# Attention output projection moved to fp16 high/low parts: weight split in setup, split head outputs per pair, three-term matmuls and rescaled residual add

A Trainium2 kernel in raw Bass, reviewed for correctness before it was run.

## The reference

~~~python
import numpy as np
import jax
import jax.numpy as jnp
def _softmax(x, axis=-1):
    return jax.nn.softmax(x, axis=axis)
def _gelu(x):
    return jax.nn.gelu(x, approximate=True)
def _silu(x):
    return jax.nn.silu(x)
def _sigmoid(x):
    return jax.nn.sigmoid(x)
def _layernorm(x, axis=-1, eps=1e-05):
    m = jnp.mean(x, axis=axis, keepdims=True)
    v = jnp.var(x, axis=axis, keepdims=True)
    return (x - m) / jnp.sqrt(v + eps)
def _scatter_add(tgt, idx, src, axis=0):
    return tgt.at[idx].add(src)
def _segment_sum(src, seg, n):
    return jax.ops.segment_sum(src, seg, n)
kernel_name = 'mk_audio_tower_d1_tok_aud1d768_r4_af593a'
def setup_inputs(seed: int=0):
    np.random.seed(seed)
    _w = jnp.asarray
    def _rec_inputs():
        import jax
        import jax.numpy as jnp
        _rk = jax.random.key(seed)
        x = 8.9527e-05 + 1.00009 * jax.random.normal(jax.random.fold_in(_rk, 1), (4, 120000), jnp.float32)
        return x
    x = _rec_inputs()
    def _L0_tok_setup():
        import jax, jax.numpy as jnp
        import numpy as np
        from jax import lax
        CONV_LAYERS = [(128, 10, 5), (128, 3, 2), (128, 3, 2), (128, 3, 2), (128, 3, 2), (128, 2, 2)]
        NUM_GROUPS = 32
        EPS = 1e-05
        EMBED_DIM = 192
        def _block(x, cw, cb, gw, gb, stride):
            y = lax.conv_general_dilated(x, cw, (stride,), 'VALID', dimension_numbers=('NCH', 'OIH', 'NCH'))
            y = y + cb[None, :, None]
            B, C, T = y.shape
            yg = y.reshape(B, NUM_GROUPS, C // NUM_GROUPS * T)
            mu = yg.mean(axis=-1, keepdims=True)
            var = yg.var(axis=-1, keepdims=True)
            yn = ((yg - mu) * lax.rsqrt(var + EPS)).reshape(B, C, T)
            yn = yn * gw[None, :, None] + gb[None, :, None]
            return jax.nn.gelu(yn)
        def _forward(x, conv_params, pw, pb):
            h = x[:, None, :]
            for (cw, cb, gw, gb), (_, _, s) in zip(conv_params, CONV_LAYERS):
                h = _block(h, cw, cb, gw, gb, s)
            h = jnp.transpose(h, (0, 2, 1))
            return jnp.einsum('bfc,ec->bfe', h, pw) + pb
        key = jax.random.key(seed)
        ks = jax.random.split(key, 16)
        inp = {'x': jax.random.normal(ks[0], (2, 80000), dtype=jnp.float32)}
        in_c = 1
        for li, (oc, k, s) in enumerate(CONV_LAYERS):
            lim = 1.0 / np.sqrt(in_c * k)
            inp[f'cw{li}'] = jax.random.uniform(jax.random.fold_in(ks[1], li), (oc, in_c, k), jnp.float32, -lim, lim)
            inp[f'cb{li}'] = jax.random.uniform(jax.random.fold_in(ks[2], li), (oc,), jnp.float32, -lim, lim)
            inp[f'gw{li}'] = jnp.ones((oc,), jnp.float32)
            inp[f'gb{li}'] = jnp.zeros((oc,), jnp.float32)
            in_c = oc
        lim = 1.0 / np.sqrt(128)
        inp['pw'] = jax.random.uniform(ks[3], (EMBED_DIM, 128), jnp.float32, -lim, lim)
        inp['pb'] = jax.random.uniform(ks[4], (EMBED_DIM,), jnp.float32, -lim, lim)
        return inp
    _L0_tok_all = _L0_tok_setup()
    _L0_tok_in = {k: v for k, v in _L0_tok_all.items() if k in ('cw0', 'cb0', 'gw0', 'gb0', 'cw1', 'cb1', 'gw1', 'gb1', 'cw2', 'cb2', 'gw2', 'gb2', 'cw3', 'cb3', 'gw3', 'gb3', 'cw4', 'cb4', 'gw4', 'gb4', 'cw5', 'cb5', 'gw5', 'gb5', 'pw', 'pb')}
    del _L0_tok_all
    def _L0_attn_setup():
        import jax, jax.numpy as jnp
        import numpy as np
        D_HEAD = 64
        IGNORE = -100000.0
        key = jax.random.key(seed)
        ks = jax.random.split(key, 5)
        B, S, D, H, M = (2, 512, 192, 12, D_HEAD)
        scale = 0.05
        return {'x': jax.random.normal(ks[0], (B, S, D), jnp.float32), 'W_Q': jax.random.normal(ks[1], (H, D, M), jnp.float32) * scale, 'b_Q': jnp.zeros((H, M), jnp.float32), 'W_K': jax.random.normal(ks[2], (H, D, M), jnp.float32) * scale, 'b_K': jnp.zeros((H, M), jnp.float32), 'W_V': jax.random.normal(ks[3], (H, D, M), jnp.float32) * scale, 'b_V': jnp.zeros((H, M), jnp.float32), 'W_O': jax.random.normal(ks[4], (H, M, D), jnp.float32) * scale, 'b_O': jnp.zeros((D,), jnp.float32)}
    _L0_attn_all = _L0_attn_setup()
    _L0_attn_in = {k: v for k, v in _L0_attn_all.items() if k in ('W_Q', 'b_Q', 'W_K', 'b_K', 'W_V', 'b_V', 'W_O', 'b_O')}
    del _L0_attn_all
    def _L0_ffn_setup():
        import jax, jax.numpy as jnp
        import numpy as np
        B, S, D, E = (8, 256, 192, 8)
        F = 4 * D
        key = jax.random.key(seed)
        ks = jax.random.split(key, 5)
        scale = 0.02
        x = jax.random.normal(ks[0], (B, S, D), jnp.float32)
        gate_w = jax.random.normal(ks[1], (D, E), jnp.float32) * scale
        gate_b = jnp.zeros((E,), jnp.float32)
        w1 = jax.random.normal(ks[2], (E, D, F), jnp.float32) * scale
        b1 = jnp.zeros((E, F), jnp.float32)
        w2 = jax.random.normal(ks[3], (E, F, D), jnp.float32) * scale
        b2 = jnp.zeros((E, D), jnp.float32)
        return {'x': x, 'gate_w': gate_w, 'gate_b': gate_b, 'w1': w1, 'b1': b1, 'w2': w2, 'b2': b2}
    _L0_ffn_all = _L0_ffn_setup()
    _L0_ffn_in = {k: v for k, v in _L0_ffn_all.items() if k in ('gate_w', 'gate_b', 'w1', 'b1', 'w2', 'b2')}
    del _L0_ffn_all
    return {'x': x, 'L0_tok_cw0': _L0_tok_in['cw0'], 'L0_tok_cb0': _L0_tok_in['cb0'], 'L0_tok_gw0': _L0_tok_in['gw0'], 'L0_tok_gb0': _L0_tok_in['gb0'], 'L0_tok_cw1': _L0_tok_in['cw1'], 'L0_tok_cb1': _L0_tok_in['cb1'], 'L0_tok_gw1': _L0_tok_in['gw1'], 'L0_tok_gb1': _L0_tok_in['gb1'], 'L0_tok_cw2': _L0_tok_in['cw2'], 'L0_tok_cb2': _L0_tok_in['cb2'], 'L0_tok_gw2': _L0_tok_in['gw2'], 'L0_tok_gb2': _L0_tok_in['gb2'], 'L0_tok_cw3': _L0_tok_in['cw3'], 'L0_tok_cb3': _L0_tok_in['cb3'], 'L0_tok_gw3': _L0_tok_in['gw3'], 'L0_tok_gb3': _L0_tok_in['gb3'], 'L0_tok_cw4': _L0_tok_in['cw4'], 'L0_tok_cb4': _L0_tok_in['cb4'], 'L0_tok_gw4': _L0_tok_in['gw4'], 'L0_tok_gb4': _L0_tok_in['gb4'], 'L0_tok_cw5': _L0_tok_in['cw5'], 'L0_tok_cb5': _L0_tok_in['cb5'], 'L0_tok_gw5': _L0_tok_in['gw5'], 'L0_tok_gb5': _L0_tok_in['gb5'], 'L0_tok_pw': _L0_tok_in['pw'], 'L0_tok_pb': _L0_tok_in['pb'], 'L0_attn_W_Q': _L0_attn_in['W_Q'], 'L0_attn_b_Q': _L0_attn_in['b_Q'], 'L0_attn_W_K': _L0_attn_in['W_K'], 'L0_attn_b_K': _L0_attn_in['b_K'], 'L0_attn_W_V': _L0_attn_in['W_V'], 'L0_attn_b_V': _L0_attn_in['b_V'], 'L0_attn_W_O': _L0_attn_in['W_O'], 'L0_attn_b_O': _L0_attn_in['b_O'], 'L0_ffn_gate_w': _L0_ffn_in['gate_w'], 'L0_ffn_gate_b': _L0_ffn_in['gate_b'], 'L0_ffn_w1': _L0_ffn_in['w1'], 'L0_ffn_b1': _L0_ffn_in['b1'], 'L0_ffn_w2': _L0_ffn_in['w2'], 'L0_ffn_b2': _L0_ffn_in['b2']}
def reference(x, L0_tok_cw0, L0_tok_cb0, L0_tok_gw0, L0_tok_gb0, L0_tok_cw1, L0_tok_cb1, L0_tok_gw1, L0_tok_gb1, L0_tok_cw2, L0_tok_cb2, L0_tok_gw2, L0_tok_gb2, L0_tok_cw3, L0_tok_cb3, L0_tok_gw3, L0_tok_gb3, L0_tok_cw4, L0_tok_cb4, L0_tok_gw4, L0_tok_gb4, L0_tok_cw5, L0_tok_cb5, L0_tok_gw5, L0_tok_gb5, L0_tok_pw, L0_tok_pb, L0_attn_W_Q, L0_attn_b_Q, L0_attn_W_K, L0_attn_b_K, L0_attn_W_V, L0_attn_b_V, L0_attn_W_O, L0_attn_b_O, L0_ffn_gate_w, L0_ffn_gate_b, L0_ffn_w1, L0_ffn_b1, L0_ffn_w2, L0_ffn_b2):
    import jax
    import jax.numpy as jnp
    def _L0_tok_ref(x, cw0, cb0, gw0, gb0, cw1, cb1, gw1, gb1, cw2, cb2, gw2, gb2, cw3, cb3, gw3, gb3, cw4, cb4, gw4, gb4, cw5, cb5, gw5, gb5, pw, pb):
        import jax, jax.numpy as jnp
        import numpy as np
        from jax import lax
        CONV_LAYERS = [(128, 10, 5), (128, 3, 2), (128, 3, 2), (128, 3, 2), (128, 3, 2), (128, 2, 2)]
        NUM_GROUPS = 32
        EPS = 1e-05
        EMBED_DIM = 192
        def _block(x, cw, cb, gw, gb, stride):
            y = lax.conv_general_dilated(x, cw, (stride,), 'VALID', dimension_numbers=('NCH', 'OIH', 'NCH'))
            y = y + cb[None, :, None]
            B, C, T = y.shape
            yg = y.reshape(B, NUM_GROUPS, C // NUM_GROUPS * T)
            mu = yg.mean(axis=-1, keepdims=True)
            var = yg.var(axis=-1, keepdims=True)
            yn = ((yg - mu) * lax.rsqrt(var + EPS)).reshape(B, C, T)
            yn = yn * gw[None, :, None] + gb[None, :, None]
            return jax.nn.gelu(yn)
        def _forward(x, conv_params, pw, pb):
            h = x[:, None, :]
            for (cw, cb, gw, gb), (_, _, s) in zip(conv_params, CONV_LAYERS):
                h = _block(h, cw, cb, gw, gb, s)
            h = jnp.transpose(h, (0, 2, 1))
            return jnp.einsum('bfc,ec->bfe', h, pw) + pb
        conv_params = [(cw0, cb0, gw0, gb0), (cw1, cb1, gw1, gb1), (cw2, cb2, gw2, gb2), (cw3, cb3, gw3, gb3), (cw4, cb4, gw4, gb4), (cw5, cb5, gw5, gb5)]
        return _forward(x, conv_params, pw, pb)
    def _L0_attn_ref(x, W_Q, b_Q, W_K, b_K, W_V, b_V, W_O, b_O):
        import jax, jax.numpy as jnp
        import numpy as np
        D_HEAD = 64
        IGNORE = -100000.0
        q = jnp.einsum('bqd,hdm->bqhm', x, W_Q) + b_Q
        k = jnp.einsum('bkd,hdm->bkhm', x, W_K) + b_K
        v = jnp.einsum('bkd,hdm->bkhm', x, W_V) + b_V
        scores = jnp.einsum('bqhm,bkhm->bhqk', q, k) / jnp.sqrt(jnp.asarray(D_HEAD, q.dtype))
        S = x.shape[1]
        causal = jnp.arange(S)[:, None] >= jnp.arange(S)[None, :]
        scores = jnp.where(causal[None, None, :, :], scores, jnp.asarray(IGNORE, scores.dtype))
        pattern = jax.nn.softmax(scores, axis=-1)
        z = jnp.einsum('bhqk,bkhm->bqhm', pattern, v)
        attn_out = jnp.einsum('bqhm,hmd->bqd', z, W_O) + b_O
        return attn_out
    def _L0_ffn_ref(x, gate_w, gate_b, w1, b1, w2, b2):
        import jax, jax.numpy as jnp
        import numpy as np
        B, S, D, E = (8, 256, 192, 8)
        F = 4 * D
        orig_shape = x.shape
        xt = x.reshape(-1, x.shape[-1])
        gates = jax.nn.softmax(xt @ gate_w + gate_b, axis=-1)
        expert_idx = jnp.argmax(gates, axis=-1)
        out = jnp.zeros_like(xt)
        n_experts = w1.shape[0]
        for e in range(n_experts):
            h = jax.nn.gelu(xt @ w1[e] + b1[e], approximate=False)
            y = h @ w2[e] + b2[e]
            out = jnp.where((expert_idx == e)[:, None], y, out)
        return out.reshape(orig_shape)
    h = _L0_tok_ref(x, L0_tok_cw0, L0_tok_cb0, L0_tok_gw0, L0_tok_gb0, L0_tok_cw1, L0_tok_cb1, L0_tok_gw1, L0_tok_gb1, L0_tok_cw2, L0_tok_cb2, L0_tok_gw2, L0_tok_gb2, L0_tok_cw3, L0_tok_cb3, L0_tok_gw3, L0_tok_gb3, L0_tok_cw4, L0_tok_cb4, L0_tok_gw4, L0_tok_gb4, L0_tok_cw5, L0_tok_cb5, L0_tok_gw5, L0_tok_gb5, L0_tok_pw, L0_tok_pb)
    h = h + _L0_attn_ref(_layernorm(h, axis=-1), L0_attn_W_Q, L0_attn_b_Q, L0_attn_W_K, L0_attn_b_K, L0_attn_W_V, L0_attn_b_V, L0_attn_W_O, L0_attn_b_O)
    h = h + _L0_ffn_ref(_layernorm(h, axis=-1), L0_ffn_gate_w, L0_ffn_gate_b, L0_ffn_w1, L0_ffn_b1, L0_ffn_w2, L0_ffn_b2)
    return h
_drawn_inputs = setup_inputs
def setup_inputs(seed=0):
    import zlib
    import numpy as np
    out = dict(_drawn_inputs(seed))
    spreads = {'L0_tok_gw0': (1.0, 0.2),
     'L0_tok_gb0': (0.0, 0.1),
     'L0_tok_gw1': (1.0, 0.2),
     'L0_tok_gb1': (0.0, 0.1),
     'L0_tok_gw2': (1.0, 0.2),
     'L0_tok_gb2': (0.0, 0.1),
     'L0_tok_gw3': (1.0, 0.2),
     'L0_tok_gb3': (0.0, 0.1),
     'L0_tok_gw4': (1.0, 0.2),
     'L0_tok_gb4': (0.0, 0.1),
     'L0_tok_gw5': (1.0, 0.2),
     'L0_tok_gb5': (0.0, 0.1),
     'L0_attn_b_Q': (0.0, 0.729),
     'L0_attn_b_K': (0.0, 0.8),
     'L0_attn_b_V': (0.0, 0.1),
     'L0_attn_b_O': (0.0, 0.1),
     'L0_ffn_gate_b': (0.0, 0.1),
     'L0_ffn_b1': (0.0, 0.1),
     'L0_ffn_b2': (0.0, 0.1)}
    factors = {}
    for name, (base, spread) in spreads.items():
        noise = np.random.default_rng([zlib.crc32(name.encode()), seed]).standard_normal(out[name].shape)
        drawn = base * np.exp(spread * noise) if base else spread * noise
        out[name] = jnp.asarray(drawn.astype(out[name].dtype))
    for name, factor in factors.items():
        out[name] = (out[name] * factor).astype(out[name].dtype)
    return out
~~~

## The kernel before

This version passed the check below.

Parts that the change does not touch are left out, as marked.

~~~python
from contextlib import ExitStack
import numpy as np
import concourse.bass as bass
from concourse import mybir
BATCH, SAMPLES = 4, 120000
COLS, PITCH = 125, 126
ROWS = [192, 96, 48, 24, 12, 6]
CONV_LAYERS, CH, GROUP = 6, 128, 4
TAPS0, STRIDE0 = 10, 5
PER_COL = SAMPLES // COLS
SUB, NBLK = 6, 32
WIN = STRIDE0 * (SUB - 1) + TAPS0
WSCALE = 64.0
BLK_STEP = SUB * STRIDE0
D, HEADS, DH, EXPERTS, FF = 192, 12, 64, 8, 768
D1 = D - 128
PAIRS = HEADS // 2
TOK = ROWS[5] * COLS
SEQ = TOK - 1
TT = -(-TOK // 128)
LASTM = TOK - 128 * (TT - 1)
TILES = BATCH * TT
SLOT_TILES = (BATCH * SEQ + EXPERTS * 127) // 128
ROW = 2 * D + 1
NO_TOKEN = 1 << 20
EPS = 1e-5
SCALE = DH ** -0.5
MASKED = -1.0e5
ACT_ENGINE, DVE_ENGINE = "act", "dve"
LN_PARTS = TT // 2
EARLY_COLS = -(-256 // ROWS[5])
# ... lines 32 to 58 left out
PROBS = 3
Z_AT = TT * 128
TILE_ORDER = (0, 4, 1, 5, 2, 3)
STEPS = 2 * TT
# ... lines 63 to 95 left out
SETUP, TOWER, PAIR, LAST_PAIR, POST, MOE = range(6)
JOBS = {SETUP: setup_jobs(), TOWER: tower_jobs(), PAIR: pair_jobs(False), LAST_PAIR: pair_jobs(True),
# ... lines 98 to 103 left out
PHASES = (SETUP, TOWER, PAIR, LAST_PAIR, POST)
# ... lines 105 to 115 left out
RING = {f: ring_positions(f) for f in PHASES}
# ... lines 117 to 122 left out
NORM_CHUNKS = {1: [5, 4] + [8] * 10 + [7], 2: [5, 4] + [8] * 4 + [7], 3: [5, 4, 8, 7], 4: [6, 6], 5: [6]}
SPLITS = [(0, d) for d in range(24)] + [(l, c) for l in range(1, 5) for c in range(len(NORM_CHUNKS[l]))]
STAGES = 4
COUNTS = {
# ... lines 127 to 141 left out
    "w_split": (1, 1, 1, 0, 0),
    "w_step": (1, 1, 1, 0, 0),
    "ln_scaled": (0, LN_PARTS, 0, 0, 0),
    "xn_high": (0, LN_PARTS, 0, 0, 0),
    "q_split": (0, 1, 1, 0, 0),
    "q_high": (0, 0, 1, 0, 0),
    "k_high": (0, 0, 1, 0, 0),
    "parts_ready": (0, 1, 1, 0, 0),
    "head0_stacked": (0, 64, 64, 0, 0),
    "head1_stacked": (0, 64, 64, 0, 0),
    "smax_done": (0, 2, STEPS, STEPS - 2, 0),
    "rinv_ready": (0, 0, STEPS, STEPS, 0),
    "h1_ready": (0, 0, 0, 0, 1),
    "scratch_stored": (16, 0, 0, 0, 64),
    "dve_step": (14, 39, 0, 0, 16),
}
def split_unit_of(layer, row):
    if layer == 0:
        return (0, 3 * (row // 24) + 2)
    return (layer, next(c for c in range(len(NORM_CHUNKS[layer])) if row < sum(NORM_CHUNKS[layer][:c + 1])))
def at(sem, phase, k, b=None, pr=None):
    setup, *each = COUNTS[sem]
    tower, pair, last_pair, post = each
    before_last = tower + (PAIRS - 1) * pair
    if phase == SETUP:
# ... lines 167 to 190 left out
ACT_ORDER = {f: act_order(f) for f in PHASES}
# ... lines 192 to 212 left out
def audio_tower(nc, ins, out):
    fp32, fp16, bf16, i32 = mybir.dt.float32, mybir.dt.float16, mybir.dt.bfloat16, mybir.dt.int32
    ALU, ACT, AX = mybir.AluOpType, mybir.ActivationFunctionType, mybir.AxisListType
    h1_dram = nc.dram_tensor("h1_scratch", (TILES, 128, D), fp32, kind="Internal").ap()
    x2_dram = nc.dram_tensor("x2_scratch", (TILES, 128, D), fp32, kind="Internal").ap()
    slot_dram = nc.dram_tensor("slot_scratch", (SLOT_TILES * 128, ROW), fp32, kind="Internal").ap()
    ctx = ExitStack()
    with ctx:
        def sb(name, shape, dt=fp32):
            return ctx.enter_context(nc.sbuf_tensor(name, shape, dt))
        def sem(name):
            return ctx.enter_context(nc.semaphore(name))
# ... lines 225 to 235 left out
        tap_sums = sb("tap_sums", [TAPS0, TAPS0 + 1])
        quad = sb("quad", [CH, TAPS0])
        ones_col = sb("ones_col", [128, 1])
        wscale_col = sb("wscale_col", [128, 1])
        carry = sb("carry", [128, 2])
        pwt = sb("pwt", [CH, D])
        channel_par = sb("channel_par", [CH, 3, CONV_LAYERS])
        pb_b = sb("pb_b", [128, D])
        bo_b = sb("bo_b", [128, D])
        gate_b = sb("gate_b", [128, EXPERTS])
        gw0 = sb("gw0", [128, EXPERTS])
        gw1 = sb("gw1", [D1, EXPERTS])
        wo = sb("wo", [128, PAIRS, D])
        bqkv = sb("bqkv", [128, 3, PAIRS])
        wqkv0 = sb("wqkv0", [128, 3, 128])
        wqkv1 = sb("wqkv1", [128, 3, 128])
        w0_parts = sb("w0_parts", [128, 2, 3, 128], fp16)
        w1_high = sb("w1_high", [128, 3, 128], fp16)
        w1_low = sb("w1_low", [128, 3, 128], fp16)
        onehot = sb("onehot", [128, TILES, EXPERTS])
        prefer = sb("prefer", [128, EXPERTS])
        bn = sb("bn", [128, 49, 6])
        mv = sb("mv", [128, 2])
        ms = sb("ms", [128, 2])
        gm = sb("gm", [128, 2])
# ... lines 261 to 279 left out
        STAGE = 8 * PITCH
        ARENA = H0 + Y1 + STAGES * STAGE
# ... lines 282 to 295 left out
            cursor[0] += n
            return a
        h5t = take(TOK)
        h = take(TT * D).rearrange("p (t d) -> p t d", d=D)
        xn = take(TT * D).rearrange("p (t d) -> p t d", d=D)
        xn_parts = take(TT * D).bitcast(fp16).rearrange("p (t n) -> p t n", t=TT)
        xn_hi = xn_parts[:, :, 0:D]
        xn_lo = [xn_parts[:, :, 2 * D - 128:2 * D], xn_parts[:, :, D:D + D1]]
        xn_operand = [xn_parts[:, :, 0:128], xn_lo[0], xn_parts[:, :, 128:128 + 2 * D1]]
        xt_parts = take(3 * TOK // 2).bitcast(fp16).rearrange("p (a t) -> p a t", a=3)
        xnt0 = take(TT * 128)
        xnt1 = take(TT * 128)
        zt = take(PAIRS * TT * 128).rearrange("p (a t) -> p a t", a=PAIRS)
        heads_first = cursor[0]
        q_full, k_full = take(TOK), take(TOK)
        q_parts = take(TOK).bitcast(fp16).rearrange("p (a t) -> p a t", a=2)
        k_parts = take(TOK).bitcast(fp16).rearrange("p (a t) -> p a t", a=2)
        q_stack = take(TOK).bitcast(fp16).rearrange("p (h t) -> p h t", h=2)
        k_stack = take(2 * TOK).bitcast(fp16).rearrange("p (h a t) -> p h a t", h=2, a=2)
        vt = take(TT * 128).rearrange("p (t c) -> p t c", c=128)
        prob = [take(TT * 128) for _ in range(PROBS)]
        probt = [take(TT * 128).rearrange("p (t c) -> p t c", c=128) for _ in range(2)]
        z = take(TT * 128).rearrange("p (t c) -> p t c", c=128)
        attention_end = cursor[0]
        cursor[0] = 0
        cwn = [None] + [take((2 if l == 5 else 3) * CH) for l in range(1, CONV_LAYERS)]
        cw0pad = take(SUB * 3 * WIN // 2).bitcast(fp16).rearrange("p (m k) -> p m k", m=SUB)
        pwn = take(2 * CH).rearrange("p (a c) -> p a c", a=2)
        cursor[0] = ARENA - EXPERTS * (FF + PAIRS * D + D)
        assert cursor[0] >= attention_end
        w1b = take(EXPERTS * FF).rearrange("p (e f) -> p e f", e=EXPERTS)
        w2 = take(EXPERTS * PAIRS * D).rearrange("p (e c d) -> p e c d", e=EXPERTS, c=FF // 128)
        b2 = take(EXPERTS * D).rearrange("p (e d) -> p e d", e=EXPERTS)
        cursor[0] = 0
        rows_of_tokens = take(TILES * ROW).rearrange("p (t r) -> p t r", r=ROW)
        before = take(128)
        ones = take(128)
        rank = take(TILES * EXPERTS).rearrange("p (t e) -> p t e", e=EXPERTS)
        per_tile = take(TILES * EXPERTS)
        running = take(TILES * EXPERTS)
        segment = take(TILES * EXPERTS)
# ... lines 337 to 361 left out
        ps = ctx.enter_context(nc.psum_tensor("ps", [128, 8 * 512], fp32))
        def slot(n):
            return ps[:, (n % 4) * 1024:(n % 4 + 1) * 1024]
        def bank(n, i):
            return ps[:, (n % 4) * 1024 + 512 * i:(n % 4) * 1024 + 512 * i + 512]
        S = {name: sem(name) for name in COUNTS}
        consts_ready = sem("consts_ready")
        weights_loaded = sem("weights_loaded")
        params_loaded = sem("params_loaded")
        slots_cleared = sem("slots_cleared")
        pads_ready = sem("pads_ready")
        cw0_stacked = sem("cw0_stacked")
        q_bias_scaled = sem("q_bias_scaled")
        experts_loaded = sem("experts_loaded")
        tokens_loaded = [sem(f"tokens_loaded_{b}") for b in range(BATCH)]
        moe_consts = sem("moe_consts")
        slots_ready = sem("slots_ready")
        scattered = sem("scattered")
        xtile_loaded = [sem(f"xtile_loaded_{par}") for par in range(2)]
        rest_loaded = [sem(f"rest_loaded_{par}") for par in range(2)]
        scatter_begun = [sem(f"scatter_begun_{par}") for par in range(2)]
        out_scattered = [sem(f"out_scattered_{par}") for par in range(2)]
        rank_full = sem("rank_full")
        xt_full, hid_full, hidt_full, y_full = sem("xt_full"), sem("hid_full"), sem("hidt_full"), sem("y_full")
        xt_taken, hid_taken, y_taken = sem("xt_taken"), sem("hid_taken"), sem("y_taken")
        hidt_taken_dve, hidt_taken_act = sem("hidt_taken_dve"), sem("hidt_taken_act")
        N_CONSTS = 15
        N_MOE_CONSTS = 12
# ... lines 390 to 406 left out
        def _(sp):
            def load(dst, src, loaded=params_loaded):
                sp.dma_start(dst, src, allow_slow_non_contiguous=True).then_inc(loaded, 16)
                n_dmas[loaded] += 1
            def col(a):
# ... lines 412 to 464 left out
            def store_tokens(b):
                wait(sp, "h1_ready", POST, 1, b)
                for src, dst in ((h, h1_dram), (xn, x2_dram)):
                    full = dst[bass.ds(b * TT, TT - 1), :, :].rearrange("t p d -> p t d")
                    sp.dma_start(full, src[:, 0:TT - 1, :]).then_inc(S["scratch_stored"], 16)
                    last = dst[bass.ds(b * TT + TT - 1, 1), 0:LASTM, :].rearrange("t p d -> p t d")
                    sp.dma_start(last, src[0:LASTM, TT - 1:TT, :]).then_inc(S["scratch_stored"], 16)
            with sp.Fori(0, BATCH - 1) as b:
                stack_heads(TOWER, b)
# ... lines 474 to 496 left out
            for pr in range(PAIRS - 1):
# ... lines 498 to 500 left out
                load_experts(range(2 + 2 * pr, min(4 + 2 * pr, EXPERTS)))
            wait(sp, "ps_full", LAST_PAIR, len(JOBS[LAST_PAIR]), b)
            for e in range(EXPERTS):
                if e == EXPERTS // 2:
# ... lines 505 to 516 left out
            def load_x(i, par, first=False):
                j = i * 2 + par
                if not first:
                    sp.wait_ge(xt_full, j - 1)
                sp.dma_start(xtile[par], slot_dram[bass.ds(j * 128, 128), 0:D]).then_inc(xtile_loaded[par], 16)
            def load_rest(i, par, first=False):
                j = i * 2 + par
                if not first:
                    sp.wait_ge(out_scattered[par], i * 16)
                    sp.wait_ge(scatter_begun[par], i)
                sp.dma_start(rest[par], slot_dram[bass.ds(j * 128, 128), D:ROW]).then_inc(rest_loaded[par], 16)
            sp.wait_ge(scattered, 16 * TILES)
            for par in range(2):
# ... lines 530 to 546 left out
        def _(pool):
            steps = [0]
            def const(ins_, wait_last=True):
                steps[0] += 1
                ins_.then_inc(consts_ready, 1)
# ... lines 552 to 573 left out
            def load_samples(b):
                x = ins["x"][b:b + 1, :] if isinstance(b, int) else ins["x"][bass.ds(b, 1), :]
                rows = x.rearrange("a (p n) -> (a p) n", n=PER_COL)
                pool.dma_start(xa[0:COLS, 0:PER_COL], rows).then_inc(S["x_loaded"], 16)
                pool.dma_start(xa[0:COLS - 1, PER_COL:PER_COL + STRIDE0], rows[1:COLS, 0:STRIDE0]
                               ).then_inc(S["x_loaded"], 16)
# ... lines 580 to 675 left out
        def _(act):
# ... lines 677 to 758 left out
            with act.Fori(0, BATCH) as b:
                layer = 0
                for g, n, kind, args in jobs_of(TOWER):
                    if kind == "conv":
# ... lines 763 to 769 left out
                        a.activation(dst.rearrange("p (k n) -> p k n", k=len(cut)), src, ACT.Identity,
                                     scale=1.0 / WSCALE).then_inc(S["act_freed"], 1)
                    elif kind == "conv0":
                        j, i = args
# ... lines 774 to 783 left out
                        a.activation(stage[:, piece % STAGES, :].rearrange("p (m n) -> p m n", m=2), src,
                                     ACT.Gelu_apprx_tanh,
                                     bias=affine[:, 1:2], scale=affine[:, 0:1]).then_inc(S["act_freed"], 1)
                    elif kind in ("q", "k", "v", "s"):
                        attention_job(TOWER, g, n, kind, args, b)
# ... lines 789 to 808 left out
                for g, n, kind, args in jobs_of(POST):
                    wait(act, "ps_full", POST, n + 1, b)
                    a.activation(xnt1[0:D1, 0:TOK], slot(g)[0:D1, 0:TOK], ACT.Copy).then_inc(S["act_freed"], 1)
            def take_hidden(j, par):
                act.wait_ge(hid_full, j + 1)
# ... lines 814 to 827 left out
        def _(dve):
# ... lines 829 to 863 left out
            for n, (kind, args, who) in enumerate(JOBS[SETUP]):
# ... lines 865 to 871 left out
                v.scalar_tensor_tensor(out=cwt[l][:, 1, :, :], in0=src, scalar=WSCALE, in1=cwt[l][:, 0, :, :],
                                       op0=ALU.mult, op1=ALU.subtract).then_inc(S["dve_freed"], 1)
            def group_stats(layer, pieces, b):
                step(last_bn[0])
# ... lines 876 to 878 left out
                v.scalar_tensor_tensor(out=ms[:, 1:2], in0=ms[:, 0:1], scalar=ms[:, 0:1], in1=mv[:, 1:2],
                                       op0=ALU.mult, op1=ALU.add).then_inc(S["channel_stats"], 1)
            def group_affine(phase, layer, g, n, b=None):
                wait(dve, "ps_full", phase, n + 1, b)
                ins_ = v.tensor_copy(gm[:, :], bank(g, 0)[:, 0:2])
                ins_.then_inc(S["dve_freed"], 1)
                dve.wait_ge(S["dve_freed"], at("dve_freed", phase, freed(phase, DVE_ENGINE, n), b))
                step(v.scalar_tensor_tensor(out=tmp[:, 0:1], in0=gm[:, 0:1], scalar=gm[:, 0:1], in1=gm[:, 1:2],
                                            op0=ALU.mult, op1=ALU.subtract))
# ... lines 888 to 903 left out
            def token_vars(tiles):
# ... lines 905 to 910 left out
                some = slice(tiles[0], tiles[-1] + 1)
                v.tensor_scalar(lnv[:, some], lnmv[:, some, 1], EPS, None, ALU.add).then_inc(S["var_ready"], 1)
            def token_norms(tiles):
                for i in tiles:
# ... lines 915 to 918 left out
            def final_layernorm(meanwhile):
# ... lines 920 to 924 left out
                step(last)
                v.tensor_scalar(lnv[:, :], lnmv[:, :, 1], EPS, None, ALU.add).then_inc(S["var_ready"], 1)
                meanwhile()
                wait(dve, "rstd_ready", POST, 1, state["b"])
                token_norms(range(TT)).then_inc(S["xn_ready"], 1)
            def scaled_part(p, b):
                two = slice(2 * p, 2 * p + 2)
                wait(dve, "rstd_ready", TOWER, CONV_LAYERS + p, b)
                v.scalar_tensor_tensor(out=lnb[:, two], in0=lnmv[:, two, 0], scalar=-1.0, in1=lnr[:, two],
                                       op0=ALU.mult, op1=ALU.mult).then_inc(S["ln_scaled"], 1)
                step(token_norms((2 * p, 2 * p + 1)))
            def low_part(p, b):
                wait(dve, "xn_high", TOWER, p + 1, b)
                for cols, low in zip((slice(0, 128), slice(128, D)), xn_lo):
                    if p < LN_PARTS - 1:
                        two = slice(2 * p, 2 * p + 2)
                        last = v.tensor_tensor(low[:, two, :], xn[:, two, cols], xn_hi[:, two, cols], ALU.subtract)
                        continue
                    for i in (2 * p, 2 * p + 1):
                        m = tile_rows(i)
                        last = v.tensor_tensor(low[0:m, i, :], xn[0:m, i, cols], xn_hi[0:m, i, cols], ALU.subtract)
                return last
            def take_token_rows(g, part, in1, last_inc=True):
                if part == 0:
                    for k in range(2):
                        last = v.tensor_tensor(h[:, 2 * k:2 * k + 2, :],
                                               bank(g, k)[:, 0:2 * D].rearrange("p (t d) -> p t d", t=2),
                                               in1(2 * k, 2, 128), ALU.add)
                else:
                    v.tensor_tensor(h[:, 4, :], bank(g, 0)[:, 0:D], in1(4, 1, 128), ALU.add)
                    last = v.tensor_tensor(h[0:LASTM, 5, :], bank(g, 0)[0:LASTM, D:2 * D], in1(5, 1, LASTM),
                                           ALU.add)
                last.then_inc(S["dve_freed"], 1)
            def halo(layer, b):
                r = ROWS[layer] * PITCH
                high, low = hs[layer]
                v.tensor_copy(high[:, r:r + PITCH], high[:, 1:1 + PITCH])
                v.tensor_copy(low[:, r:r + PITCH], low[:, 1:1 + PITCH]).then_inc(S["halo_done"], 1)
            def split(unit, b):
                src, high, low = split_views(*unit)
                n = SPLITS.index(unit) + 1
                v.tensor_copy(high, src).then_inc(S["hi_done"], 1)
                dve.wait_ge(S["hi_done"], at("hi_done", TOWER, n, b))
                v.tensor_tensor(low, src, high, ALU.subtract).then_inc(S["lo_done"], 1)
            def wait_split(unit, b):
                wait(dve, "hi_done", TOWER, SPLITS.index(unit) + 1, b)
                wait(dve, "lo_done", TOWER, SPLITS.index(unit) + 1, b)
            def attention_job(phase, n, kind, args, b, pr=None):
# ... lines 973 to 985 left out
                elif kind == "pt":
                    (k,) = args
                    i = TILE_ORDER[k % TT]
                    m = tile_rows(i)
                    src = slot(g).rearrange("p (t c) -> p t c", c=128)
                    w = min(i + 1, 4)
                    v.tensor_copy(probt[k % 2][:, 0:w, 0:m], src[:, 0:w, 0:m]).then_inc(S["dve_freed"], 1)
                    wait(dve, "act_freed", phase, exp_done(phase, k), b, pr)
                    v.reciprocal(rinv[0:m, k:k + 1], rsum[0:m, k:k + 1]).then_inc(S["rinv_ready"], 1)
                else:
                    assert kind == "zt"
                    a = PAIRS - 1 if pr is None else pr
                    dst = zt[:, a, 0:TOK] if pr is None else zt[:, bass.ds(a, 1), 0:TOK].rearrange("p a t -> p (a t)")
                    bias = bqkv[:, 2, a:a + 1] if pr is None else bqkv[:, 2, bass.ds(a, 1)]
                    v.tensor_scalar(dst, slot(g)[:, 0:TOK], bias, None, ALU.add).then_inc(S["dve_freed"], 1)
            last_bn = [None]
            def split_samples(phase, b=None):
                wait(dve, "x_loaded", phase, 32 if phase == SETUP else 0, b)
                main = xa[:, 0:PER_COL].rearrange("p (n k) -> p n k", k=BLK_STEP)
                tail = xa[:, BLK_STEP:BLK_STEP + PER_COL].rearrange("p (n k) -> p n k", k=BLK_STEP)[:, :, 0:WIN - BLK_STEP]
                v.tensor_copy(xstack[:, :, 0:BLK_STEP], main)
                step(v.tensor_copy(xstack[:, :, BLK_STEP:WIN], tail))
                v.tensor_tensor(xstack[:, :, WIN:WIN + BLK_STEP], main, xstack[:, :, 0:BLK_STEP], ALU.subtract)
                v.tensor_tensor(xstack[:, :, WIN + BLK_STEP:2 * WIN], tail, xstack[:, :, BLK_STEP:WIN], ALU.subtract)
                v.tensor_copy(xstack[:, :, 2 * WIN:3 * WIN], xstack[:, :, 0:WIN]).then_inc(S["x_split"], 1)
            def samples_job(phase, n, b=None):
                kind, args, _ = JOBS[phase][n]
                g = slot_of(phase, n)
                if kind == "xt":
# ... lines 1015 to 1018 left out
                    dst = xt[:, half * i:half * i + half, :].rearrange("p (k n) c -> p k (n c)", k=2)
                    v.tensor_copy(dst, src).then_inc(S["dve_freed"], 1)
                elif kind in ("gram", "taps"):
                    wait(dve, "ps_full", phase, n + 1, b)
                    dst, m = (gram, WIN) if kind == "gram" else (tap_sums, TAPS0)
                    v.tensor_copy(dst[:, 0:m], bank(g, 0)[0:m, 0:m])
                    v.tensor_copy(dst[:, m:m + 1], bank(g, 1)[0:m, 0:1]).then_inc(S["dve_freed"], 1)
                elif kind == "chan":
                    wait(dve, "ps_full", phase, n + 1, b)
# ... lines 1028 to 1031 left out
                    v.tensor_tensor(quad[:, :], bank(g, 0)[:, 0:TAPS0], cw0n[:, :], ALU.mult
                                    ).then_inc(S["dve_freed"], 1)
                    dve.wait_ge(S["dve_freed"], at("dve_freed", phase, freed(phase, DVE_ENGINE, n), b))
                    step(v.reduce_sum(mv[:, 0:1], quad[:, :], AX.X))
                    step(v.scalar_tensor_tensor(out=tmp[:, 0:1], in0=ms[:, 0:1], scalar=2.0, in1=bias,
                                                op0=ALU.mult, op1=ALU.subtract))
                    step(v.tensor_tensor(tmp[:, 1:2], tmp[:, 0:1], bias, ALU.mult))
                    v.scalar_tensor_tensor(out=ms[:, 1:2], in0=mv[:, 0:1], scalar=1.0 / count,
                                           in1=tmp[:, 1:2], op0=ALU.mult, op1=ALU.add
                                           ).then_inc(S["channel_stats"], 1)
                else:
                    assert (kind, args) == ("group", (0,))
                    group_affine(phase, 0, g, n, b)
            split_samples(SETUP)
            dve.wait_ge(params_loaded, 16 * n_dmas[params_loaded])
            v.tensor_scalar(bqkv[:, 0, :], bqkv[:, 0, :], SCALE, None, ALU.mult).then_inc(q_bias_scaled, 1)
            for n, (kind, args, who) in enumerate(JOBS[SETUP]):
                if kind in ("xt", "gram", "taps", "chan", "group"):
                    samples_job(SETUP, n)
            leave()
            with dve.Fori(0, BATCH) as b:
                enter(TOWER, b)
                pieces = 0
                for n, (kind, args, who) in enumerate(JOBS[TOWER]):
                    g = n
                    if kind == "conv0":
                        wait(dve, "act_freed", TOWER, freed(TOWER, ACT_ENGINE, n), b)
                        split((0, 3 * args[0] + args[1]), b)
                    elif kind == "group":
                        (layer,) = args
                        group_stats(layer, pieces, b)
                        pieces = 0
# ... lines 1064 to 1089 left out
                    elif kind == "embed":
# ... lines 1091 to 1093 left out
                        if p < LN_PARTS - 1:
                            v.tensor_tensor(h[:, 2 * p:2 * p + 2, :], two,
                                            pb_b[:, :].unsqueeze(1).to_broadcast([128, 2, D]), ALU.add
                                            ).then_inc(S["dve_freed"], 1)
                        else:
                            v.tensor_tensor(h[:, TT - 2, :], two[:, 0, :], pb_b[:, :], ALU.add)
                            v.tensor_tensor(h[0:LASTM, TT - 1, :], two[0:LASTM, 1, :], pb_b[0:LASTM, :], ALU.add
                                            ).then_inc(S["dve_freed"], 1)
                        dve.wait_ge(S["dve_freed"], at("dve_freed", TOWER, freed(TOWER, DVE_ENGINE, n), b))
                        token_vars((2 * p, 2 * p + 1))
                        if p >= 1:
# ... lines 1105 to 1111 left out
                    elif kind == "xtr" and DVE_ENGINE in who:
                        wait(dve, "ps_full", TOWER, n + 1, b)
                        v.tensor_copy(xt_parts[:, args[0], :], bank(g, 0).bitcast(fp16)[:, 0:TOK]
                                      ).then_inc(S["dve_freed"], 1)
                    elif kind in ("q", "k", "s"):
                        attention_job(TOWER, n, kind, args, b)
# ... lines 1118 to 1132 left out
                    m = tile_rows(i)
                    last = v.tensor_tensor(h[0:m, i, :], h[0:m, i, :], bo_b[0:m, :], ALU.add)
                step(last)
                for n, (kind, args, who) in enumerate(JOBS[POST]):
                    g = slot_of(POST, n)
                    if DVE_ENGINE not in who or (kind, args) == ("xt", (0,)):
                        continue
                    if kind in ("xt", "gram", "taps", "chan", "group"):
                        samples_job(POST, n, b)
                        continue
                    wait(dve, "ps_full", POST, n + 1, b)
                    if kind == "wo":
                        take_token_rows(g, args[0], lambda i, k, m: h[0:m, i, :] if k == 1 else h[:, i:i + 2, :])
                        dve.wait_ge(S["dve_freed"], at("dve_freed", POST, freed(POST, DVE_ENGINE, n), b))
                        if args[0] == 0:
                            token_stats(range(4))
                        else:
                            final_layernorm(lambda: samples_job(POST, job_index(POST, "xt", (0,)), b))
                            wait(dve, "xn_ready", POST, 1, b)
                            v.memset(spare[:, 2:3], 0.0).then_inc(S["h1_ready"], 1)
                    elif kind == "tr":
                        v.tensor_copy(xnt0[:, 0:TOK], slot(g)[:, 0:TOK]).then_inc(S["dve_freed"], 1)
                    elif kind == "gate":
                        src = bank(g, 0)[:, 0:TT * EXPERTS].rearrange("p (t e) -> p t e", e=EXPERTS)
                        v.tensor_tensor(logits[:, 0:TT - 1, :], src[:, 0:TT - 1, :],
                                        gate_b[:, :].unsqueeze(1).to_broadcast([128, TT - 1, EXPERTS]), ALU.add)
                        v.tensor_tensor(logits[0:LASTM, TT - 1, :], src[0:LASTM, TT - 1, :], gate_b[0:LASTM, :],
                                        ALU.add).then_inc(S["dve_freed"], 1)
                        dve.wait_ge(S["dve_freed"], at("dve_freed", POST, freed(POST, DVE_ENGINE, n), b))
                        step(v.reduce_max(best[:, :], logits[:, :, :], AX.X))
                        step(v.tensor_tensor(pick[:, :, :], logits[:, :, :],
# ... lines 1164 to 1172 left out
                    else:
                        v.tensor_copy(spare[:, 4 + n:5 + n], bank(g, 0)[:, 0:1]).then_inc(S["dve_freed"], 1)
                leave()
            total = [0]
# ... lines 1177 to 1240 left out
        def _(pe):
            t = nc.tensor
            def slot_free(phase, n, b=None, pr=None):
# ... lines 1244 to 1256 left out
                if phase != SETUP and n == 0:
                    wait(pe, "act_freed", phase, 0, b, pr)
                    wait(pe, "dve_freed", phase, 0, b, pr)
                if n >= 4:
                    for engine, name in ((ACT_ENGINE, "act_freed"), (DVE_ENGINE, "dve_freed")):
# ... lines 1262 to 1265 left out
            def samples_job(phase, n, b=None):
# ... lines 1267 to 1284 left out
                elif kind == "taps":
                    wait(pe, "dve_freed", phase, freed(phase, DVE_ENGINE, before(n)), b)
                    carry_wait(g)
                    for m in range(SUB):
# ... lines 1289 to 1300 left out
                elif kind == "chan":
                    wait(pe, "dve_freed", phase, freed(phase, DVE_ENGINE, before(n)), b)
                    last = t.matmul(bank(g, 0)[:, 0:TAPS0 + 1], cw0f[:, :], tap_sums[:, :], start=True, stop=True)
                else:
# ... lines 1305 to 1310 left out
            for n, (kind, args, who) in enumerate(JOBS[SETUP]):
# ... lines 1312 to 1334 left out
                last.then_inc(S["ps_full"], 1)
            def token_transposes(g, part):
                for i in range(TT):
                    m = tile_rows(i)
# ... lines 1339 to 1348 left out
            def attention_job(phase, n, kind, args, b, pr=None):
# ... lines 1350 to 1352 left out
                if kind in ("q", "k"):
                    if kind == "q":
                        wait(pe, "w_split", phase, 0, b, pr)
                    if kind == "q" and phase == TOWER:
                        wait(pe, "dve_freed", TOWER, freed(TOWER, DVE_ENGINE, n - 1), b)
                        wait(pe, "act_freed", TOWER, freed(TOWER, ACT_ENGINE, n - 1), b)
                    w = 0 if kind == "q" else 1
# ... lines 1360 to 1407 left out
                elif kind == "z":
# ... lines 1409 to 1413 left out
                    done = job_index(phase, "pt", (k,))
                    wait(pe, "dve_freed", phase, freed(phase, DVE_ENGINE, done), b, pr)
                    if i >= 4:
                        wait(pe, "act_freed", phase, freed(phase, ACT_ENGINE, done), b, pr)
                    for c in range(i + 1):
                        kk = tile_rows(c)
                        last = t.matmul(slot(g)[0:m, Z_AT:Z_AT + DH], probt[k % 2][0:kk, c, 0:m],
                                        vt[0:kk, c, DH * hh:DH * hh + DH], start=c == 0, stop=c == i)
                else:
                    assert kind == "zt"
                    done = job_index(phase, "z", (STEPS - 1,))
                    wait(pe, "act_freed", phase, freed(phase, ACT_ENGINE, done), b, pr)
                    for i in range(TT):
                        m = tile_rows(i)
                        last = t.transpose(slot(g)[:, 128 * i:128 * i + m], z[0:m, i, :], ident[0:m, 0:m])
                last.then_inc(S["ps_full"], 1)
            pe.wait_ge(params_loaded, 16 * n_dmas[params_loaded])
            with pe.Fori(0, BATCH) as b:
                for n, (kind, args, who) in enumerate(JOBS[TOWER]):
                    g = n
                    if kind in ("q", "k", "v", "s"):
                        attention_job(TOWER, n, kind, args, b)
                        continue
                    slot_free(TOWER, n, b)
                    if kind == "conv0":
                        j, i = args
                        for k in range(2):
                            last = t.matmul(bank(g, k)[:, 0:4 * PITCH], cw0t[:, 2 * i + k, :],
                                            xt[:, 4 * j:4 * j + 4, :].rearrange("p k c -> p (k c)"),
                                            start=True, stop=True)
# ... lines 1444 to 1490 left out
                for n, (kind, args, who) in enumerate(JOBS[POST]):
                    g = slot_of(POST, n)
                    if (kind, args) != ("tr", (1,)):
                        slot_free(POST, n, b)
                    if (kind, args) == ("tr", (0,)):
                        slot_free(POST, n + 1, b)
                    if kind in ("xt", "gram", "taps", "chan", "group"):
                        samples_job(POST, n, b)
                        continue
                    if kind == "wo":
                        tiles = range(4) if args[0] == 0 else range(4, TT)
                        for q, i in enumerate(tiles):
                            m = tile_rows(i)
                            for a in range(PAIRS):
                                last = t.matmul(bank(g, q // 2)[0:m, (q % 2) * D:(q % 2 + 1) * D],
                                                zt[:, a, 128 * i:128 * i + m], wo[:, a, :], start=a == 0,
                                                stop=a == PAIRS - 1)
                    elif kind == "tr":
                        if args[0] == 0:
                            wait(pe, "xn_ready", POST, 1, b)
                        last = token_transposes(g, args[0])
                    elif kind == "gate":
                        wait(pe, "dve_freed", POST, freed(POST, DVE_ENGINE, job_index(POST, "tr", (0,))), b)
                        wait(pe, "act_freed", POST, freed(POST, ACT_ENGINE, job_index(POST, "tr", (1,))), b)
                        for i in range(TT):
                            m = tile_rows(i)
                            dst = bank(g, 0)[0:m, EXPERTS * i:EXPERTS * (i + 1)]
                            t.matmul(dst, xnt0[:, 128 * i:128 * i + m], gw0[:, :], start=True, stop=False)
                            last = t.matmul(dst, xnt1[0:D1, 128 * i:128 * i + m], gw1[:, :], start=False, stop=True)
# ... lines 1520 to 1523 left out
            wait(pe, "act_freed", MOE, 0)
            wait(pe, "dve_freed", MOE, 0)
            pe.wait_ge(moe_consts, 3)
            choice = onehot[:, :, :].rearrange("p t e -> p (t e)")
            t.matmul(bank(0, 0)[:, 0:TILES * EXPERTS], before, choice, start=True, stop=True)
            t.matmul(bank(0, 1)[:, 0:TILES * EXPERTS], ones, choice, start=True, stop=True).then_inc(rank_full, 1)
            pe.wait_ge(slots_ready, 2)
            def make_xt(i, par):
# ... lines 1532 to 1553 left out
            def make_y(e, j, par, first=False):
# ... lines 1555 to 1562 left out
                t.matmul(dst, ones[0:1, :], b2[0:1, bass.ds(e, 1), :].rearrange("p a d -> p (a d)"), start=False,
                         stop=True).then_inc(y_full, 1)
            def expert_of(j):
                return pe.value_load(tile_expert[0:1, bass.ds(j, 1)] if not isinstance(j, int)
# ... lines 1567 to 1592 left out
_INS = (["x"] + [f"L0_tok_{p}{l}" for l in range(CONV_LAYERS) for p in ("cw", "cb", "gw", "gb")]
        + ["L0_tok_pw", "L0_tok_pb"] + [f"L0_attn_{p}_{q}" for q in "QKVO" for p in ("W", "b")]
        + ["L0_ffn_gate_w", "L0_ffn_gate_b", "L0_ffn_w1", "L0_ffn_b1", "L0_ffn_w2", "L0_ffn_b2"])
def kernel(**inputs):
# ... lines 1597 to 1600 left out
    for name in _INS:
        a = np.ascontiguousarray(inputs[name])
        arrays[f"in_{name}"] = a
        args[name] = nc.dram_tensor(f"in_{name}", a.shape, mybir.dt.from_np(a.dtype), kind="ExternalInput").ap()
    out = nc.dram_tensor("out", (BATCH, SEQ, D), mybir.dt.float32, kind="ExternalOutput").ap()
# ... lines 1606 to 1609 left out
~~~

## The change

The W_O product used fp32 operands on the PE. This version splits W_O, scaled by 64, into fp16 high and low parts once in setup. It splits each pair's transposed head output the same way as it leaves PSUM, then sums high·high, high·low and low·high in fp32 PSUM. The raw W_O moves into the setup part of the arena, and the residual add divides by 64 again.

~~~diff
--- before.py
+++ after.py
@@ -150,8 +150,9 @@
     "head0_stacked": (0, 64, 64, 0, 0),
     "head1_stacked": (0, 64, 64, 0, 0),
     "smax_done": (0, 2, STEPS, STEPS - 2, 0),
     "rinv_ready": (0, 0, STEPS, STEPS, 0),
+    "zt_high": (0, 0, 1, 1, 0),
     "h1_ready": (0, 0, 0, 0, 1),
     "scratch_stored": (16, 0, 0, 0, 64),
     "dve_step": (14, 39, 0, 0, 16),
 }
@@ -244,9 +245,9 @@
         bo_b = sb("bo_b", [128, D])
         gate_b = sb("gate_b", [128, EXPERTS])
         gw0 = sb("gw0", [128, EXPERTS])
         gw1 = sb("gw1", [D1, EXPERTS])
-        wo = sb("wo", [128, PAIRS, D])
+        wo_parts = sb("wo_parts", [128, 2, PAIRS, D], fp16)
         bqkv = sb("bqkv", [128, 3, PAIRS])
         wqkv0 = sb("wqkv0", [128, 3, 128])
         wqkv1 = sb("wqkv1", [128, 3, 128])
         w0_parts = sb("w0_parts", [128, 2, 3, 128], fp16)
@@ -304,9 +305,9 @@
         xn_operand = [xn_parts[:, :, 0:128], xn_lo[0], xn_parts[:, :, 128:128 + 2 * D1]]
         xt_parts = take(3 * TOK // 2).bitcast(fp16).rearrange("p (a t) -> p a t", a=3)
         xnt0 = take(TT * 128)
         xnt1 = take(TT * 128)
-        zt = take(PAIRS * TT * 128).rearrange("p (a t) -> p a t", a=PAIRS)
+        zt_parts = take(PAIRS * TT * 128).bitcast(fp16).rearrange("p (a c t) -> p a c t", a=PAIRS, c=2)
         heads_first = cursor[0]
         q_full, k_full = take(TOK), take(TOK)
         q_parts = take(TOK).bitcast(fp16).rearrange("p (a t) -> p a t", a=2)
         k_parts = take(TOK).bitcast(fp16).rearrange("p (a t) -> p a t", a=2)
@@ -320,8 +321,9 @@
         cursor[0] = 0
         cwn = [None] + [take((2 if l == 5 else 3) * CH) for l in range(1, CONV_LAYERS)]
         cw0pad = take(SUB * 3 * WIN // 2).bitcast(fp16).rearrange("p (m k) -> p m k", m=SUB)
         pwn = take(2 * CH).rearrange("p (a c) -> p a c", a=2)
+        wo = take(PAIRS * D).rearrange("p (a d) -> p a d", a=PAIRS)
         cursor[0] = ARENA - EXPERTS * (FF + PAIRS * D + D)
         assert cursor[0] >= attention_end
         w1b = take(EXPERTS * FF).rearrange("p (e f) -> p e f", e=EXPERTS)
         w2 = take(EXPERTS * PAIRS * D).rearrange("p (e c d) -> p e c d", e=EXPERTS, c=FF // 128)
@@ -371,8 +373,10 @@
         slots_cleared = sem("slots_cleared")
         pads_ready = sem("pads_ready")
         cw0_stacked = sem("cw0_stacked")
         q_bias_scaled = sem("q_bias_scaled")
+        wo_high = sem("wo_high")
+        wo_split = sem("wo_split")
         experts_loaded = sem("experts_loaded")
         tokens_loaded = [sem(f"tokens_loaded_{b}") for b in range(BATCH)]
         moe_consts = sem("moe_consts")
         slots_ready = sem("slots_ready")
@@ -943,18 +947,19 @@
                     for i in (2 * p, 2 * p + 1):
                         m = tile_rows(i)
                         last = v.tensor_tensor(low[0:m, i, :], xn[0:m, i, cols], xn_hi[0:m, i, cols], ALU.subtract)
                 return last
-            def take_token_rows(g, part, in1, last_inc=True):
+            def add_output_rows(g, part):
+                def add(src, rows):
+                    return v.scalar_tensor_tensor(out=rows, in0=src, scalar=1.0 / WSCALE, in1=rows, op0=ALU.mult,
+                                                  op1=ALU.add)
                 if part == 0:
                     for k in range(2):
-                        last = v.tensor_tensor(h[:, 2 * k:2 * k + 2, :],
-                                               bank(g, k)[:, 0:2 * D].rearrange("p (t d) -> p t d", t=2),
-                                               in1(2 * k, 2, 128), ALU.add)
+                        last = add(bank(g, k)[:, 0:2 * D].rearrange("p (t d) -> p t d", t=2),
+                                   h[:, 2 * k:2 * k + 2, :])
                 else:
-                    v.tensor_tensor(h[:, 4, :], bank(g, 0)[:, 0:D], in1(4, 1, 128), ALU.add)
-                    last = v.tensor_tensor(h[0:LASTM, 5, :], bank(g, 0)[0:LASTM, D:2 * D], in1(5, 1, LASTM),
-                                           ALU.add)
+                    add(bank(g, 0)[:, 0:D], h[:, 4, :])
+                    last = add(bank(g, 0)[0:LASTM, D:2 * D], h[0:LASTM, 5, :])
                 last.then_inc(S["dve_freed"], 1)
             def halo(layer, b):
                 r = ROWS[layer] * PITCH
                 high, low = hs[layer]
@@ -994,11 +999,16 @@
                     v.reciprocal(rinv[0:m, k:k + 1], rsum[0:m, k:k + 1]).then_inc(S["rinv_ready"], 1)
                 else:
                     assert kind == "zt"
                     a = PAIRS - 1 if pr is None else pr
-                    dst = zt[:, a, 0:TOK] if pr is None else zt[:, bass.ds(a, 1), 0:TOK].rearrange("p a t -> p (a t)")
+                    high, low = (zt_parts[:, a, c, 0:TOK] if pr is None else
+                                 zt_parts[:, bass.ds(a, 1), c, 0:TOK].rearrange("p a t -> p (a t)")
+                                 for c in range(2))
                     bias = bqkv[:, 2, a:a + 1] if pr is None else bqkv[:, 2, bass.ds(a, 1)]
-                    v.tensor_scalar(dst, slot(g)[:, 0:TOK], bias, None, ALU.add).then_inc(S["dve_freed"], 1)
+                    v.tensor_scalar(high, slot(g)[:, 0:TOK], bias, None, ALU.add).then_inc(S["zt_high"], 1)
+                    wait(dve, "zt_high", phase, 1, b, pr)
+                    v.scalar_tensor_tensor(out=low, in0=slot(g)[:, 0:TOK], scalar=bias, in1=high, op0=ALU.add,
+                                           op1=ALU.subtract).then_inc(S["dve_freed"], 1)
             last_bn = [None]
             def split_samples(phase, b=None):
                 wait(dve, "x_loaded", phase, 32 if phase == SETUP else 0, b)
                 main = xa[:, 0:PER_COL].rearrange("p (n k) -> p n k", k=BLK_STEP)
@@ -1047,8 +1057,12 @@
             v.tensor_scalar(bqkv[:, 0, :], bqkv[:, 0, :], SCALE, None, ALU.mult).then_inc(q_bias_scaled, 1)
             for n, (kind, args, who) in enumerate(JOBS[SETUP]):
                 if kind in ("xt", "gram", "taps", "chan", "group"):
                     samples_job(SETUP, n)
+            v.tensor_scalar(wo_parts[:, 0, :, :], wo, WSCALE, None, ALU.mult).then_inc(wo_high, 1)
+            dve.wait_ge(wo_high, 1)
+            v.scalar_tensor_tensor(out=wo_parts[:, 1, :, :], in0=wo, scalar=WSCALE, in1=wo_parts[:, 0, :, :],
+                                   op0=ALU.mult, op1=ALU.subtract).then_inc(wo_split, 1)
             leave()
             with dve.Fori(0, BATCH) as b:
                 enter(TOWER, b)
                 pieces = 0
@@ -1141,9 +1155,9 @@
                         samples_job(POST, n, b)
                         continue
                     wait(dve, "ps_full", POST, n + 1, b)
                     if kind == "wo":
-                        take_token_rows(g, args[0], lambda i, k, m: h[0:m, i, :] if k == 1 else h[:, i:i + 2, :])
+                        add_output_rows(g, args[0])
                         dve.wait_ge(S["dve_freed"], at("dve_freed", POST, freed(POST, DVE_ENGINE, n), b))
                         if args[0] == 0:
                             token_stats(range(4))
                         else:
@@ -1427,8 +1441,9 @@
                         m = tile_rows(i)
                         last = t.transpose(slot(g)[:, 128 * i:128 * i + m], z[0:m, i, :], ident[0:m, 0:m])
                 last.then_inc(S["ps_full"], 1)
             pe.wait_ge(params_loaded, 16 * n_dmas[params_loaded])
+            pe.wait_ge(wo_split, 1)
             with pe.Fori(0, BATCH) as b:
                 for n, (kind, args, who) in enumerate(JOBS[TOWER]):
                     g = n
                     if kind in ("q", "k", "v", "s"):
@@ -1500,12 +1515,13 @@
                     if kind == "wo":
                         tiles = range(4) if args[0] == 0 else range(4, TT)
                         for q, i in enumerate(tiles):
                             m = tile_rows(i)
-                            for a in range(PAIRS):
+                            terms = [(a, c, w) for a in range(PAIRS) for c, w in ((0, 0), (0, 1), (1, 0))]
+                            for k, (a, c, w) in enumerate(terms):
                                 last = t.matmul(bank(g, q // 2)[0:m, (q % 2) * D:(q % 2 + 1) * D],
-                                                zt[:, a, 128 * i:128 * i + m], wo[:, a, :], start=a == 0,
-                                                stop=a == PAIRS - 1)
+                                                zt_parts[:, a, c, 128 * i:128 * i + m], wo_parts[:, w, a, :],
+                                                start=k == 0, stop=k == len(terms) - 1)
                     elif kind == "tr":
                         if args[0] == 0:
                             wait(pe, "xn_ready", POST, 1, b)
                         last = token_transposes(g, args[0])
~~~

## The check

The check is the build for the chip, then a run in the instruction-level simulator with its race detector on. The run must end, and the outputs must be finite and agree with the reference within bounds. The ways it can end:

A. it passes
B. a data race: two accesses to the same memory (SBUF, PSUM or DRAM) that nothing orders, a PSUM bank conflict among them
C. a semaphore race: a wait that different increments can meet, or an increment or clear that is not ordered with a wait and can change what the wait sees
D. deadlock or hang: instructions wait on each other for ever, whether the build finds the cycle, the simulator stops, or the run times out
E. NaN or inf turns up in an output or on the way
F. wrong values: finite, but they differ from the reference by more than the check allows
G. a read of memory that was never written or still holds another tile's data, or an access out of bounds
H. the build refuses the kernel: no space, an operand or instruction that the hardware rules do not allow, or a check of the builder such as low-precision accumulation
I. the chip stops the program with an error

## The review, before the run

**Raw `wo` in the arena (least trusted).** It now follows `pwn`. Its start is 4·384 + 256 (`cwn`) + 6·3·35/2 = 315 (`cw0pad`) + 256 (`pwn`) = 2363 floats, and it ends at 3515. That range also holds `h5t`, `h` and `xn` later, and it appears to lie inside the first layer's activations.

- The load is in elided lines. PE's existing `params_loaded` wait just before its tower loop suggests that semaphore covers `wo`.
- DVE waits for the full count, `dve.wait_ge(params_loaded, 16 * n_dmas[params_loaded])`, well before the split.
- The hazard is a tower write landing before the split has read `wo`. PE runs `pe.wait_ge(wo_split, 1)` before its first conv0 matmul. ACT takes pieces only after `ps_full`, and DVE's `split` waits for `act_freed`. The visible tower writes therefore follow both reads.
- A setup-time writer in floats 2363 to 3515 would break this. The visible setup targets (`xstack`, `xt`, `gram`, `cwt`) are used in POST or across batches, so they should not sit there. The definitions are elided, so this is the residual doubt.

**Setup deadlock.** DVE reaches the split after its setup sample jobs. PE issues its setup jobs before waiting for `wo_split`. There is no cycle.

**Same-engine read after write.** The Trainium skill's VectorE page says program order does not make this safe. The weight split waits for `wo_high` at 1. The head split waits for `zt_high` between the two instructions. Both are closed.

**`zt_high` counts.** The entry is `(0, 0, 1, 1, 0)`. One `zt` job runs per PAIR trip and one in LAST_PAIR, which is 5 + 1 = 6 per batch and 24 in all. The wait with k = 1 should reach 6b + pr + 1 in PAIR and 6b + 6 in LAST_PAIR. Only DVE increments it, so no other increment can satisfy the wait.

**`zt_parts` from DVE to PE.** `dve_freed` moved to the low write, which itself follows `zt_high`. PE's first POST job waits for all earlier `dve_freed`, so both halves have landed. The PSUM slot is released only after its second read. Rewriting in the next batch keeps the old order.

**Shapes and space.**
- 6·768 floats viewed as fp16 give `[128, 6, 2, 768]`. The last tile reads columns 640 to 750, and all of those are written.
- `wo_parts` takes 2·6·192·2 = 4608 bytes per partition, exactly what the old `wo` took.
- The dynamic slice keeps a size-1 pair dimension before the same `p a t -> p (a t)` merge as before.

**Operand rules.**
- Each `scalar_tensor_tensor` has at most one PSUM input, and its SBUF inputs start at partition 0.
- The split outputs to SBUF are fp16, as the existing splits already do.
- The register-held `bias` was already a pointer scalar in `tensor_scalar`. Its use in `scalar_tensor_tensor`, together with dynamic `high` and `low`, is a small build risk.

**Accumulation groups.** Each output tile has 18 consecutive matmuls, with `start=k == 0` and `stop=k == len(terms) - 1`. Two tiles share a bank but run one after the other. The second start clears bits, not data, so the finished first tile is kept. The output is 192 columns of fp32, within one bank.

**Arithmetic.** High is fp16(64·W) and low is 64·W − high. The head low part is (z + bias) − high, with the bias included in both. The three pairs `((0, 0), (0, 1), (1, 0))` drop only low·low, roughly 2^-22 relative. `add` computes src/64 + h in place, after `bo_b` was added and `step(last)` waited for. The part 0 views are `[128, 2, 192]` on both sides, and part 1 uses `[0:LASTM]` consistently. W_O near 0.05 gives scaled values around 3, far from fp16 overflow. An expert flip would need a near-tie in the gate at about 1e-6, which is unlikely over 2996 tokens.

**Leftover names.** `zt` and `take_token_rows` do not survive in any visible line. A stray use in elided code would stop the build.

Chances: A 86%, B 4%, C 1%, D 1%, E 1%, F 3%, G 1%, H 3%, I 0%.

Forecast: A.

## The result

The version passed the check. It also gave the right result on a Trainium2 chip.

## Why

The version passed the check and gave the right result on a Trainium2 chip. No run with a part left out is shown, so what follows is read from the code, and every slip named is not run.

**Raw `wo` in the arena.** `wo` follows `pwn` and spans floats 2363 to 3515 from that zero. The memory serves the tower and attention later, so both weight-split instructions must read it first. They stand on DVE ahead of its `Fori` loop, after `dve.wait_ge(params_loaded, 16 * n_dmas[params_loaded])`. PE passes `pe.wait_ge(wo_split, 1)` before any tower matmul. The visible ACT tower writes evacuate those matmuls, though their waits on `ps_full` are in elided lines, and DVE's first tower `split` waits for `act_freed`. Moving the split into the loop would, from the second batch on, have read `wo` after the arena held other data.

**Weight split on one engine.** The second instruction reads `wo_parts[:, 0, :, :]`, which the first writes. The Trainium skill's VectorE page reports stale reads between consecutive DVE instructions with no semaphore. `dve.wait_ge(wo_high, 1)` closes this. `wo_split` rises only with the second instruction, so PE sees both halves.

**Head split and its count.** `high` is written with an increment of `zt_high`, and `wait(dve, "zt_high", phase, 1, b, pr)` precedes the instruction that reads it. The entry `(0, 0, 1, 1, 0)` gives five PAIR trips plus one LAST_PAIR, six per batch and 24 in all. With a 0 for LAST_PAIR the table would count five per batch. The wait in the second batch's first pair would then ask for 6, already reached in the first batch, and `high` would be read unordered. The body of `at` is elided, so this follows its visible first lines.

**PSUM slot and `zt_parts`.** The slot is now read twice. `dve_freed` sits on the second read, which also writes `low`. Left on the first instruction, it would have let PE reuse the slot, or read `low`, too early. PE's first POST job waits for the `dve_freed` total of the earlier phases, so all six pairs are complete before the `wo` matmuls.

**Layout.** 4608 floats viewed as fp16 make 9216 elements, or 6·2·768. The last tile reads columns 640 to 750, and the writes cover 0 to `TOK` = 750.

**Accumulation.** Each output tile sums 6·3 = 18 matmuls with `start=k == 0`. Keeping the old `start=a == 0` would have marked three matmuls as first. By the skill's PSUM page a first matmul overwrites, so pair 0 would have kept only its last term. The two tiles sharing a bank run one after the other. The second start clears bits, not the first tile's data.

**Arithmetic.** The weights carry 64 and the head parts carry 1. `scalar=1.0 / WSCALE` in `add_output_rows` removes the 64, and omitting it would have made the attention term 64 times too large. `bias` enters both `high` and `low`, so the parts sum to z plus bias up to fp16 rounding of `low`.

**Not settled.** The load of `wo`, some layout lines and other setup writers are elided. The passing run, not the printed code, closes those. The margin to the bounds is not shown.

## On a chip

The DVE read-after-write that was measured stale on silicon without a semaphore is ordered here by the waits on `wo_high` and `zt_high`. A simulator pass alone leaves open how the PE treats very small fp16 values in `low`, on which nothing is shown. Here the chip run gave the right result.

## The review in hindsight

The forecast was right. The deciding step was the trace of raw `wo`: both reads sit before DVE's loop, and PE cannot start the tower before `wo_split`. The `zt_high` count of six per batch and the check that `dve_freed` moved to the second PSUM read closed the other two doors.

Two details are loose. "That range also holds `h5t`, `h` and `xn` later" was not worked out. If those buffers start at the same zero, `h5t` ends at 750 and `h` at 1902, both below 2363. The overlap is with `xn` (1902 to 3054) and `xn_parts` (3054 to 4206).

The precision estimate "drop only low·low, roughly 2^-22 relative" leaves out the rounding of `low` itself. Head outputs are not scaled by 64, so for small values `low` falls among fp16's subnormals, with a fixed step of 2^-24. Neither changes the forecast.

## What to carry to other kernels

When one evacuation of a PSUM slot becomes two instructions on one in-order engine, move the release to the second and put a semaphore wait between them if the second reads what the first wrote. When a one-time weight is moved into memory that is reused later, name its last reader and find the wait that holds back the first later writer on each engine and DMA queue. When one matmul becomes several terms of a sum, recompute the start and stop conditions over all the terms, and check that a scale put into one factor is taken out once.
